# A change to a kernel

A Trainium2 kernel in raw Bass for eight cores. Each change is traced through the code before it is run; then its result is given, and at the end why.

## The inputs

From the reference program:

~~~python
kernel_name = 'mk_seq_postln_d1_jaxref_r8_28b925'
_drawn_inputs = setup_inputs
def setup_inputs(seed: int=0):
    np.random.seed(seed)
    _w = jnp.asarray
    def _L0_attn_setup():
        import math
        import jax, jax.numpy as jnp
        import numpy as np
        B, T, C, H = (8, 128, 128, 16)
        HD = C // H
        key = jax.random.key(seed)
        ks = jax.random.split(key, 7)
        return {'x': jax.random.normal(ks[0], (B, T, C), dtype=jnp.float32), 'Wattn': jax.random.normal(ks[1], (C, 3 * C), dtype=jnp.float32) * 0.02, 'battn': jax.random.normal(ks[2], (3 * C,), dtype=jnp.float32) * 0.02, 'Wproj': jax.random.normal(ks[3], (C, C), dtype=jnp.float32) * 0.02, 'bproj': jax.random.normal(ks[4], (C,), dtype=jnp.float32) * 0.02, 'embk': jax.random.normal(ks[5], (T, HD), dtype=jnp.float32) * 0.02, 'embv': jax.random.normal(ks[6], (T, HD), dtype=jnp.float32) * 0.02}
    _L0_attn_in = _L0_attn_setup()
    def _L0_ffn_setup():
        import jax, jax.numpy as jnp
        import numpy as np
        B, S, H, I, E_ROUTED, TOP_K = (8, 256, 128, 256, 8, 2)
        def _expert(x, Wg, Wu, Wd):
            return jax.nn.silu(x @ Wg.T) * (x @ Wu.T) @ Wd.T
        key = jax.random.key(seed)
        ks = jax.random.split(key, 9)
        s = 0.02
        return {'x': jax.random.normal(ks[0], (B, S, H), dtype=jnp.float32), 'Wg_s': jax.random.normal(ks[1], (I, H), dtype=jnp.float32) * s, 'Wu_s': jax.random.normal(ks[2], (I, H), dtype=jnp.float32) * s, 'Wd_s': jax.random.normal(ks[3], (H, I), dtype=jnp.float32) * s, 'Wg': jax.random.normal(ks[4], (E_ROUTED, I, H), dtype=jnp.float32) * s, 'Wu': jax.random.normal(ks[5], (E_ROUTED, I, H), dtype=jnp.float32) * s, 'Wd': jax.random.normal(ks[6], (E_ROUTED, H, I), dtype=jnp.float32) * s, 'Wr': jax.random.normal(ks[7], (E_ROUTED, H), dtype=jnp.float32) * s, 'rb': jnp.zeros((E_ROUTED,), dtype=jnp.float32)}
    _L0_ffn_in = _L0_ffn_setup()
    _d = {'L0_attn_x': _L0_attn_in['x'], 'L0_attn_Wattn': _L0_attn_in['Wattn'], 'L0_attn_battn': _L0_attn_in['battn'], 'L0_attn_Wproj': _L0_attn_in['Wproj'], 'L0_attn_bproj': _L0_attn_in['bproj'], 'L0_attn_embk': _L0_attn_in['embk'], 'L0_attn_embv': _L0_attn_in['embv'], 'L0_ffn_Wg_s': _L0_ffn_in['Wg_s'], 'L0_ffn_Wu_s': _L0_ffn_in['Wu_s'], 'L0_ffn_Wd_s': _L0_ffn_in['Wd_s'], 'L0_ffn_Wg': _L0_ffn_in['Wg'], 'L0_ffn_Wu': _L0_ffn_in['Wu'], 'L0_ffn_Wd': _L0_ffn_in['Wd'], 'L0_ffn_Wr': _L0_ffn_in['Wr'], 'L0_ffn_rb': _L0_ffn_in['rb']}
    _x0 = _d['L0_attn_x']
    _d['L0_attn_x'] = jax.random.normal(jax.random.fold_in(jax.random.key(seed), 1), (16, 256, 128), dtype=_x0.dtype)
    del _x0
    return _d
def setup_inputs(seed=0):
    import zlib
    import numpy as np
    out = dict(_drawn_inputs(seed))
    spreads = {'L0_ffn_rb': (0.0, 0.8)}
    factors = {'L0_attn_Wattn': 7.242,
     'L0_attn_battn': 8.0,
     'L0_attn_Wproj': 6.179,
     'L0_attn_bproj': 2.747,
     'L0_attn_embk': 8.0,
     'L0_attn_embv': 8.0,
     'L0_ffn_Wg_s': 6.703,
     'L0_ffn_Wu_s': 6.509,
     'L0_ffn_Wd_s': 6.449,
     'L0_ffn_Wg': 8.0,
     'L0_ffn_Wu': 8.0,
     'L0_ffn_Wd': 8.0,
     'L0_ffn_Wr': 8.0}
    for name, (base, spread) in spreads.items():
        noise = np.random.default_rng([zlib.crc32(name.encode()), seed]).standard_normal(out[name].shape)
        drawn = base * np.exp(spread * noise) if base else spread * noise
        out[name] = jnp.asarray(drawn.astype(out[name].dtype))
    for name, factor in factors.items():
        out[name] = (out[name] * factor).astype(out[name].dtype)
    return out
~~~

## The kernel

This version passes the check below. Parts that the changes do not touch are left out, as marked.

~~~python
from contextlib import ExitStack
import concourse.bass as bass
from concourse import mybir
ALU = mybir.AluOpType
ACT = mybir.ActivationFunctionType
AX = mybir.AxisListType
F32 = mybir.dt.float32
F16 = mybir.dt.float16
BF16 = mybir.dt.bfloat16
I32 = mybir.dt.int32
CORES = 8
P = 128
EPS = 1e-5
H = 16
class LayerNorm:
    STEPS = 10
    ROOT_BITS = float(0x5f3759df - (1 << 22))
    def __init__(self, sb, name, rows):
        self.rows = rows
        self.stats = sb(name + "_stats", [P, rows, 6], F32)
        self.mean_var = sb(name + "_mean_var", [P, rows, 2], F32)
        work = sb(name + "_work", [P, 4, rows], F32)
        self.half, self.root, self.prod, self.square = (work[:, i, :] for i in range(4))
    def before(self, step):
        made = [self.rows, self.rows, 1, 1, 1, 1, 1, 2, 2, 1]
        return sum(made[:step])
    def count(self):
        return self.before(self.STEPS)
# ... lines 29 to 61 left out
def layer_norm_apply(nc, dve, root_ready, value, dst, src, w, done):
    dve.wait_ge(root_ready, value)
    for i in range(w.rows):
        nc.vector.tensor_scalar(dst[:, i, :], src[:, i, :], w.mean_var[:, i, 0:1], w.root[:, i:i + 1], ALU.subtract,
                                ALU.mult).then_inc(done, 1)
def attention_and_experts(nc, x, first, Wkv, xT1, bv, Wp, bp, ekrows, evrows, Wup, Wdn, WrT, rb,
                          ident_in, masks_in, quad_mask_in, seld_in, causal_in, tri_in, out):
    B, T, C = x.shape
    D = C // H
    REL = T - P
    G = T // 8
    PAIRS = G // 2
    SCALE = 1.0 / float(D) ** 0.5
    QUADS = H // 4
    E1, I = Wup.shape[2], Wup.shape[3]
    E = E1 - 1
    TILES = B * T // P
    CH = T // P
    TOK = T
    UNITS = 2 * E1
    SUMS = E1 * CH
    RANK = 5
    LAG, KEPT = 4, 10
    HELD = 5
    FLUSH = 1
    assert B == 2 and C == P and T == 2 * P and D == 8 and I == 2 * P
    ctx = ExitStack()
    with ctx:
        def sem(name):
            return ctx.enter_context(nc.semaphore(name))
        def sb(name, shape, dt):
            return ctx.enter_context(nc.sbuf_tensor(name, shape, dt))
# ... lines 94 to 97 left out
        wdnh = sb("wdnh", [P, E1, 2, C], F16)
        wdnl = sb("wdnl", [P, E1, 2, C], F16)
# ... lines 100 to 112 left out
        ln2 = [LayerNorm(sb, f"ln2_{c}", CH) for c in range(B)]
        eps_col = sb("eps_col", [P, 1], F32)
        std = sb("std", [P, CH], F32)
# ... lines 116 to 123 left out
        weight = [sb(f"weight{c}", [P, CH, E1], F32) for c in range(B)]
# ... lines 125 to 138 left out
        ESW = T + 8
# ... lines 140 to 156 left out
        WB = [P * (g // (G // 2) + 1) for g in range(G)]
        PB = [sum(WB[:g]) for g in range(G)]
# ... lines 159 to 163 left out
        S = [ctx.enter_context(nc.psum_tensor(f"S{i}", [P, 512], F32)) for i in range(4)]
        TB = [ctx.enter_context(nc.psum_tensor(f"TB{i}", [P, 512], F32)) for i in range(3)]
        XB = ctx.enter_context(nc.psum_tensor("XB", [P, 512], F32))
        by_unit = qbd[:, :, :, :].rearrange("p a g c -> p (a g c)").bitcast(F32)
        acc = [by_unit[:, TOK * c:TOK * (c + 1)].rearrange("p (i c) -> p i c", i=CH) for c in range(0, 2)]
        res = [by_unit[:, TOK * c:TOK * (c + 1)].rearrange("p (i c) -> p i c", i=CH) for c in range(2, 4)]
        sg = [by_unit[:, TOK * i:TOK * (i + 1)] for i in range(4, 4 + HELD)]
        hid = [by_unit[:, TOK * i:TOK * (i + 1)] for i in range(4 + HELD, 4 + 2 * HELD)]
        hidh, hidl = ([quads[:, TOK * i:TOK * (i + 1)] for i in range(at, at + KEPT)] for at in (0, KEPT))
        SEL = TB + [XB]
        GU, DB = TB + S[0:2], S[2:4]
        rows = XB[:, 0:2 * C].rearrange("p (i c) -> p i c", i=2)
        LG = XB[:, T:T + TILES * E]
        qd = [nc.dram_tensor(f"qd{m}", [2, D, H, (T // 2, T)[m]], F16, kind="Internal").ap() for m in range(B)]
        qk_by_channel = [nc.dram_tensor(f"{name}_by_channel", [2, P, T], F16, kind="Internal").ap() for name in "qk"]
        y1d = [nc.dram_tensor(f"y1d{n}", [H // 4, P, T], F32, kind="Internal").ap() for n in range(B)]
        rdend = [nc.dram_tensor(f"rdend{n}", [H, T], F32, kind="Internal").ap() for n in range(B)]
        Z2_ROW = H * 2 * 4 * 8
        Y2_BLOCK = 32 * Z2_ROW + 4 * 8
        y2d = [nc.dram_tensor(f"y2d{n}", [4, Y2_BLOCK], F32, kind="Internal").ap() for n in range(B)]
        def by_channel(n):
            src = y1d[n][0, 0, 0:1]
            return bass.AP(tensor=src.tensor, offset=src.offset, ap=[[T, D], [32 * T, H], [1, T]])
        def own_windows(n, a, half):
            src = y2d[n][2 * a, 4 * 8 * half:4 * 8 * half + 1]
            return bass.AP(tensor=src.tensor, offset=src.offset, ap=[[2 * 4 * 8, D * H], [D * Z2_ROW + 8, 8], [1, 8]])
        def by_window(y):
            return y[:, :].rearrange("p (w a j) -> p a w j", a=2, j=8)
        def turned_windows(y):
            return y[:, :].rearrange("p (a w j) -> p a w j", a=2, j=8)
# ... lines 194 to 256 left out
        x1_done = sem("x1_done")
        rden_done = sem("rden_done")
        ysum_done = [sem("ysum_by_vector"), sem("ysum_by_gpsimd")]
        yT_done = [sem("yT_by_vector"), sem("yT_by_gpsimd")]
        xpb_done = sem("xpb_done")
        proj_ready = sem("proj_ready")
        xturn_ready = sem("xturn_ready")
        xh_done = sem("xh_done")
        xl_done = sem("xl_done")
        logit_ready = sem("logit_ready")
        logit_done = sem("logit_done")
        half_turned = sem("half_turned")
        gate_done = sem("gate_done")
        rank_chain = sem("rank_chain")
        ones_done = sem("ones_done")
        up_ready = sem("up_ready")
        silu_done = sem("silu_done")
        hid_done = sem("hid_done")
        hi_done = sem("hidh_done")
        lo_done = sem("hidl_done")
        down_ready = sem("down_ready")
        acc_done = sem("acc_done")
        ln2_chain = sem("ln2_chain")
        eps_ready = sem("eps_ready")
        std_done = sem("std_done")
        root_done = sem("root_done")
        lo_v = sem("hidl_by_vector")
        fin_done = sem("fin_done")
        stored = sem("stored")
        ORDER = [15, 14, 13, 12, 11, 10, 1, 0, 9, 8, 3, 2, 7, 6, 5, 4]
        assert sorted(ORDER) == list(range(PAIRS))
        def bank(o, n):
            return S[(o + 2 * n) % 4]
        GROUPS = [(28, 1), (28, 0), (24, 1), (24, 0), (20, 1), (20, 0), (0, 0), (16, 1), (16, 0), (4, 0), (12, 0),
                  (8, 0)]
        SLOT = [[4, 5, 6, 7, 8, 9, 10, 11, 12, 13, None, None], [3, 4, 5, 6, 8, 9, 10, 11, 12, 13, None, None]]
        NG = len(GROUPS)
        PT1_LAST = 7
        BY_DVE = [[2, 4, 7, 9], [1, 3, 4, 5, 7, 9, 10]]
        BY_ACT = [[i for i in range(NG) if i not in by_dve] for by_dve in BY_DVE]
        Y_ORDER = list(range(4))
        Y_ACT = Y_ORDER[0::2]
        Y_DVE = Y_ORDER[1::2]
        GP = G // 4
        PIECES = [3, 2, 0, 1]
        PIECE_AT = [0, 4, 6, 12]
        def count(g, gs):
            return sum(1 for j in gs if j <= g)
        def y_bank(i, n):
            if i < 2:
                return bank(i, n)
            return bank(2 + i % 2, n) if n else TB[i % 2]
        def y_ready_wait(eng, n, i):
            eng.wait_ge(y_ready, n * len(Y_ORDER) + Y_ORDER.index(i) + 1)
        def y_out_wait(eng, n, i):
            if i in Y_ACT:
                eng.wait_ge(y_out_a, n * len(Y_ACT) + Y_ACT.index(i) + 1)
            else:
                eng.wait_ge(y_out_v, n * len(Y_DVE) + Y_DVE.index(i) + 1)
        def group_out_wait(eng, n, g):
            done, by = (tr_out_a, BY_ACT) if g in BY_ACT[n] else (tr_out_v, BY_DVE)
            eng.wait_ge(done, sum(map(len, by[:n])) + count(g, by[n]))
        def spare_unit(n):
            return {B * E1 - 3: B * UNITS - HELD, B * E1 - 2: B * UNITS - HELD + 1}.get(n)
        def down_bank(n):
            spare = spare_unit(n)
            return DB[n % 2] if spare is None else GU[spare % HELD]
        def by_head(part, g0, groups):
            return (qbd[:, part, g0:g0 + groups, :].rearrange("p g (h t) -> p g h t", h=H),
                    qs[0][:, part, 8 * g0:8 * (g0 + groups)].rearrange("p (g t) -> p g t", t=8).unsqueeze(2)
                    .broadcast_to([P, groups, H, 8]),
                    masks[:, 0, :].rearrange("p (h t) -> p h t", h=H).unsqueeze(1).broadcast_to([P, groups, H, 8]))
        def by_token(m, p):
            return (q2[m][:, p * GP:p * GP + GP, :].rearrange("p g (h t) -> p g h t", h=H),
                    q2rep[m][:, :, 8 * p * GP:8 * (p + 1) * GP].rearrange("p h (g t) -> p g h t", t=8),
                    masks[:, 1, :].rearrange("p (h t) -> p h t", h=H).unsqueeze(1).broadcast_to([P, GP, H, 8]))
        def by_quad_head(quad):
            return (q_quad[:, quad, :, :].rearrange("p g (h t) -> p g h t", t=8),
                    q_spread[:, quad, :].rearrange("p (g t) -> p g t", t=8).unsqueeze(2).broadcast_to([P, G, 4, 8]),
                    quad_mask[:, :].rearrange("p (h t) -> p h t", t=8).unsqueeze(1).broadcast_to([P, G, 4, 8]))
        def normalise(ops, eng, n):
            eng.wait_ge(y1_back[n], 32)
            eng.wait_ge(y2_back[n], 4 * 16)
            ops.tensor_tensor(turned_windows(yT2[n]), by_window(yT1[n]), turned_windows(yT2[n]),
                              ALU.add).then_inc(ysum_done[n], 1)
            eng.wait_ge(ysum_done[n], 1)
            ops.tensor_tensor(by_window(yT1[n]), turned_windows(yT2[n]), by_window(rden[n]),
                              ALU.mult).then_inc(yT_done[n], 1)
        block = ctx.enter_context(nc.Block())
        @block.sync
        def _(sp):
            def spill_q(m):
                sp.wait_ge(qlo_done, m + 1)
                for a in range(2):
                    sp.dma_start(qd[m][a].rearrange("d h t -> h d t"),
                                 qs[m][:, a, 0:qd[m].shape[3]]).then_inc(q_spill[m], 16)
            def spread_q(m):
                sp.wait_ge(q_spill[m], 32)
                src = qd[m].rearrange("a d h t -> (a d) (h t)")
                sp.dma_start(q2rep[m][:, :, :].rearrange("p h t -> p (h t)"),
                             src.unsqueeze(1).broadcast_to([2 * D, 8, src.shape[1]])).then_inc(q2rep_in[m], 16)
            def spill_quads(i, part_done, src, spilled):
                sp.wait_ge(*part_done)
                sp.dma_start(qk_by_channel[i].rearrange("a c t -> c a t"), src[:, :, :]).then_inc(spilled, 16)
            def spread_quads(i, parts, dst, spilled, landed):
                sp.wait_ge(spilled, 16)
                for part, a in enumerate(parts):
                    sp.dma_start(dst[32 * part:32 * part + 32, :, :],
                                 qk_by_channel[i][a].rearrange("(q c) t -> c q t", q=QUADS)).then_inc(landed, 16)
            def spill_y1(n):
                y_out_wait(sp, n, 0)
                y_out_wait(sp, n, 1)
                sp.dma_start(y1d[n].rearrange("j p t -> p j t"), z1[:, :, :]).then_inc(y1_spill[n], 16)
            def back_y1(n):
                sp.wait_ge(y1_spill[n], 16)
                sp.dma_start(yT1[n][:, :], by_channel(n)).then_inc(y1_back[n], 16)
            def spill_rden(n):
                sp.wait_ge(sums_out, n + 1)
                sp.dma_start(rdend[n].rearrange("h (g t) -> g h t", t=8),
                             sums_turned[n][:, :].rearrange("g (h t) -> g h t", t=8)).then_inc(rden_spill[n], 16)
            def spread_rden(n):
                sp.wait_ge(rden_spill[n], 16)
                sp.dma_start(rden[n][:, :], rdend[n].unsqueeze(0).broadcast_to([D, H, T])).then_inc(y1_back[n], 16)
            def spill_y2(n):
                y_out_wait(sp, n, 2)
                y_out_wait(sp, n, 3)
                for quad in range(4):
                    at = slice(32 * quad, 32 * quad + 32)
                    sp.dma_start(y2d[n][quad, 0:32 * Z2_ROW].rearrange("(p f) -> p f", p=32),
                                 z2[at, :, :, :].rearrange("p h w j -> p (h w j)")).then_inc(y2_spill[n][quad // 2], 16)
            def back_y2(n):
                for a in range(2):
                    sp.wait_ge(y2_spill[n][a], 32)
                    for half in range(2):
                        at = P * a + T // 4 * half
                        sp.dma_start(yT2[n][:, at:at + T // 4].rearrange("p (w j) -> p w j", j=8),
                                     own_windows(n, a, half)).then_inc(y2_back[n], 16)
            def load_xb(n):
                sp.dma_start(xb[n][:, :, :], x[n].rearrange("(i p) c -> p i c", p=P)).then_inc(xb_in[n], 16)
# ... lines 396 to 413 left out
            sp.dma_start(evw[:, :, :, :, :].rearrange("p b j r d -> p (b j r d)"), evrows).then_inc(ev_in, 16)
            load_xb(0)
            load_xb(1)
            sp.dma_start(bp_bc[:, :], bp.partition_broadcast(P)).then_inc(bp_in, 16)
            sp.dma_start(wp[:, :], Wp).then_inc(wp_in, 16)
            sp.dma_start(wr32[:, :], WrT).then_inc(router_in, 16)
            sp.dma_start(rb_bc[:, :], rb.partition_broadcast(P)).then_inc(router_in, 16)
            sp.dma_start(tri[:, :, :].rearrange("p a b -> p (a b)"), tri_in).then_inc(router_in, 16)
            spill_rden(0)
            spill_y1(0)
            spread_rden(0)
            back_y1(0)
            spill_y2(0)
            back_y2(0)
            spill_rden(1)
            spill_y1(1)
            spread_rden(1)
            back_y1(1)
            spill_y2(1)
            back_y2(1)
            o = out.rearrange("b (i p) c -> p (b i) c", p=P)
            for c in range(B):
                sp.wait_ge(fin_done, (c + 1) * CH)
                sp.dma_start(o[:, c * CH:c * CH + CH, :], res[c][:, :, :]).then_inc(stored, 16)
            sp.wait_ge(stored, 16 * B)
        @block.gpsimd
        def _(pool):
            for base, width in ((0, P), (PB[G // 2], 2 * P)):
                by_group = prob[:, base:base + G // 2 * width].rearrange("p (g w) -> p g w", w=width)
                for part in range(2):
                    g = part * G // 4
                    nc.gpsimd.memset(by_group[:, g:g + G // 4, width - P + 8 * g + 16:width], 0.0).then_inc(prob_zeroed, 1)
            def residual(n):
                pool.wait_ge(xb_in[n], 16)
                nc.gpsimd.tensor_tensor(xpb[n][:, :, :], xb[n][:, :, :],
                                        bp_bc[:, :].unsqueeze(1).broadcast_to([P, 2, C]), ALU.add).then_inc(xpb_done, 1)
            def split_weights(i, hi, lo):
                pool.wait_ge(w32_in[i], 16)
                nc.gpsimd.tensor_copy(hi, w32[:, i % 2, :]).then_inc(w_hi_done, 1)
                pool.wait_ge(w_hi_done, i + 1)
                nc.gpsimd.tensor_tensor(lo, w32[:, i % 2, :], hi, ALU.subtract).then_inc(w_lo_done, 1)
            def load_weights(i, src):
                if i >= 2:
                    pool.wait_ge(w_lo_done, i - 1)
                pool.dma_start(w32[:, i % 2, :], src).then_inc(w32_in[i], 16)
            pool.wait_ge(k_spread_in, 4 * 16)
            pool.wait_ge(q2rep_in[1], 16)
            pool.wait_ge(ev_in, 16)
            for w in range(2):
                load_weights(w, Wup[:, w, :, :].rearrange("p e i -> p (e i)"))
            pool.wait_ge(bp_in, 16)
            residual(0)
            pool.wait_ge(q2_done, 2 + len(PIECES))
            split_weights(0, wuph[:, 0, :, :].rearrange("p e i -> p (e i)"),
                          wupl[:, 0, :, :].rearrange("p e i -> p (e i)"))
            pool.wait_ge(router_in, 3 * 16)
            nc.gpsimd.tensor_copy(wrh[:, :], wr32[:, :]).then_inc(wr_done, 1)
            residual(1)
            pool.wait_ge(wr_done, 1)
            nc.gpsimd.tensor_tensor(wrl[:, :], wr32[:, :], wrh[:, :], ALU.subtract).then_inc(wr_done, 1)
            split_weights(1, wuph[:, 1, :, :].rearrange("p e i -> p (e i)"),
                          wupl[:, 1, :, :].rearrange("p e i -> p (e i)"))
            pool.wait_ge(y2_back[0], 4 * 16)
            load_weights(2, Wdn.rearrange("p e a c -> p (e a c)"))
            pool.wait_ge(x1_done, 2)
            split_weights(2, wdnh[:, :, :, :].rearrange("p e a c -> p (e a c)"),
                          wdnl[:, :, :, :].rearrange("p e a c -> p (e a c)"))
            def low(n):
                pool.wait_ge(hi_done, n + 1)
                nc.gpsimd.tensor_tensor(hidl[n % KEPT][:, :], hid[n % HELD][:, :], hidh[n % KEPT][:, :],
                                        ALU.subtract).then_inc(lo_done, 1)
            for n in range(B * UNITS):
                low(n)
                if n == 2 * PROJECT_AT - 4:
                    normalise(nc.gpsimd, pool, 1)
        @block.tensor
        def _(pe):
            def keep_warm(times):
                for _ in range(times):
                    nc.tensor.matmul(TB[2][:, 0:P], warm[:, :], warm[:, :], start=True, stop=True)
            def project_q(m, bank_):
                pe.wait_ge(xT_in[m], 16)
                nc.tensor.matmul(bank_, wq, xTb[m][:, :], start=True, stop=True).then_inc(q_ready, 1)
            def project_k(m, bank_):
                pe.wait_ge(wk_scaled, 1)
                nc.tensor.matmul(bank_, wk, xTb[m][:, :], start=True, stop=True).then_inc(k_ready, 1)
            def project_v(m, bank_):
                for i in range(2):
                    last = nc.tensor.matmul(bank_[:, C * i:C * i + C], xTb[m][:, P * i:P * i + P], wv, start=True,
                                            stop=True)
                last.then_inc(v_ready, 1)
            def select(s):
                g = G - 4 * (s + 1)
                if s == 3:
                    pe.wait_ge(qlo_done, 2)
                    pe.wait_ge(klo_done, 2)
                for a in range(2):
                    pe.wait_ge((qbdh_v, qbdl_v)[a], min(s, 2) + 1)
                    last = nc.tensor.matmul(SEL[s][64 * a:64 * a + 64, :], seld[:, :],
                                            qbd[:, a, g:g + 4, :].rearrange("p g c -> p (g c)"),
                                            start=True, stop=True, tile_position=(0, 64 * a))
                last.then_inc(sel_ready, 1)
            def by_head_wait(n, o):
                if n == 0 and o in PIECE_AT[2:]:
                    pe.wait_ge(qbdh_v, PIECE_AT.index(o) + 2)
                    pe.wait_ge(qbdl_v, PIECE_AT.index(o) + 2)
                elif n and o == 0:
                    pe.wait_ge(quad_v, QUADS)
                    pe.wait_ge(k_spread_in, 4 * 16)
            def by_token_wait(n, o):
                if n == 0 and o in (0, 2, 4, 8):
                    pe.wait_ge(sel_done, (0, 2, 4, 8).index(o) + 1)
                if o in PIECE_AT:
                    i = PIECE_AT.index(o)
                    if n or i >= 2:
                        pe.wait_ge(q2_done, 2 + i + 1 if n else i - 1)
            def scores(n, o):
                j = ORDER[o]
# ... lines 532 to 625 left out
            def turn_sums(n):
                pe.wait_ge(rden_done, n + 1)
                nc.tensor.transpose(TB[2][0:G, 0:P], sums[n][:, :], ident[:, :]).then_inc(sums_ready, 1)
            def project_out(n):
                if n == 0:
                    pe.wait_ge(v_done, 2)
                else:
                    pe.wait_ge(xl_done, n)
                    pe.wait_ge(logit_done, n)
                pe.wait_ge(wp_in, 16)
                pe.wait_ge(yT_done[n], 1)
                for i in range(2):
                    last = nc.tensor.matmul(XB[:, C * i:C * i + C], yT1[n][:, P * i:P * i + P], wp[:, :], start=(i == 0),
                                            stop=True, skip_group_check=True)
                last.then_inc(proj_ready, 1)
            def turn_rows(n):
                pe.wait_ge(x1_done, 2 * n + 2)
                for i in range(2):
                    last = nc.tensor.transpose(XB[:, P * i:P * i + P], acc[n][:, i, :], ident[:, :])
                last.then_inc(xturn_ready, 1)
            def router(c):
                pe.wait_ge(xl_done, c + 1)
                pe.wait_ge(wr_done, 2)
                for t in range(c * CH, c * CH + CH):
                    o = LG[:, E * t:E * t + E]
                    xh, xl = xTh[:, P * t:P * t + P], xTl[:, P * t:P * t + P]
                    nc.tensor.matmul(o, xh, wrh[:, :], start=(t == c * CH), stop=False, skip_group_check=True)
                    nc.tensor.matmul(o, xh, wrl[:, :], start=False, stop=False, skip_group_check=True)
                    end = nc.tensor.matmul(o, xl, wrh[:, :], start=False, stop=True, skip_group_check=True)
                end.then_inc(logit_ready, 1)
            pe.wait_ge(warm_ready, 1)
            keep_warm(26)
# ... lines 658 to 712 left out
            def up(c, u):
# ... lines 714 to 720 left out
                    pe.wait_ge(sums_out, 2)
                elif n >= len(TB):
                    y_out_wait(pe, 1, n - len(TB) + 2)
                xh, xl = xTh[:, c * TOK:c * TOK + TOK], xTl[:, c * TOK:c * TOK + TOK]
                for w in range(2):
                    b = GU[n % HELD][:, w * TOK:w * TOK + TOK]
                    wh, wl = (t[:, w, e, P * half:P * half + P] for t in (wuph, wupl))
                    nc.tensor.matmul(b, wh, xh, start=(w == 0), stop=False, skip_group_check=True)
                    nc.tensor.matmul(b, wh, xl, start=False, stop=False, skip_group_check=True)
                    end = nc.tensor.matmul(b, wl, xh, start=False, stop=True, skip_group_check=True)
                end.then_inc(up_ready, 1)
            def down(n):
                spare = spare_unit(n)
                if spare is not None:
                    pe.wait_ge(hid_done, spare + 1)
                elif n >= 2:
                    pe.wait_ge(acc_done, (n - 1 if n < B * E1 - 1 else n - 3) * CH)
                else:
                    y_out_wait(pe, 1, n)
                pe.wait_ge(w_lo_done, 3)
                e = n % E1
                for half in range(2):
                    pe.wait_ge(hi_done, 2 * n + half + 1)
                    pe.wait_ge(lo_done, 2 * n + half + 1)
                    for i in range(CH):
                        hh, hl = (t[(2 * n + half) % KEPT][:, P * i:P * i + P] for t in (hidh, hidl))
                        o = down_bank(n)[:, P * i:P * i + P]
                        nc.tensor.matmul(o, hh, wdnh[:, e, half, :], start=(half == 0 and i == 0), stop=False,
                                         skip_group_check=True)
                        nc.tensor.matmul(o, hh, wdnl[:, e, half, :], start=False, stop=False, skip_group_check=True)
                        end = nc.tensor.matmul(o, hl, wdnh[:, e, half, :], start=False, stop=(half == 1),
                                               skip_group_check=True)
                end.then_inc(down_ready, 1)
            pe.wait_ge(w_lo_done, 2)
            for c in range(B):
                for e in range(E1):
                    n = c * E1 + e
                    up(c, 2 * e)
                    if n >= LAG and not c * E1 <= n < c * (E1 + FLUSH):
                        down(n - LAG)
                    up(c, 2 * e + 1)
                    if e == 0:
                        router(c)
                    if c == 0 and e == PROJECT_AT:
                        project_out(1)
                    if c == 0 and e == TURN_AT:
                        turn_rows(1)
                for n in range((c + 1) * E1 - LAG, (c + 1) * E1 - LAG + (FLUSH, LAG)[c]):
                    down(n)
        @block.scalar
        def _(act):
            def bias_q(m):
                act.wait_ge(q_ready, m + 1)
                if m:
                    act.wait_ge(k_ready, m + 1)
                nc.scalar.activation(qs[m][:, 0, :], XB[:, 0:T], ACT.Identity, bias=bqk_col[:, 0:1]).then_inc(qhi_done, 1)
            def bias_k(m, kb):
                act.wait_ge(k_ready, m + 1)
                nc.scalar.activation(ks[m][:, 0, :], kb, ACT.Identity, bias=bks_col[:, 0:1]).then_inc(khi_done, 1)
            def exps(n, o):
                j = ORDER[o]
                act.wait_ge(max_done, n * PAIRS + o + 1)
                if n and o in (0, 12):
                    act.wait_ge(tr_ready, n * NG - (2 if o == 0 else 0))
                W2 = 16 * (j + 1)
                for a in range(2):
                    g = 2 * j + a
                    last = nc.scalar.activation(prob[:, PB[g]:PB[g] + W2], bank(o, n)[:, 256 * a:256 * a + W2],
                                                ACT.Exp, bias=nmax[:, g:g + 1], accum_out=sums[n][:, g:g + 1])
                last.then_inc(exp_done, 1)
            def turned(n, i):
                g0, blk = GROUPS[i]
                act.wait_ge(tr_ready, n * NG + i + 1)
                dst = pt1[:, P * (g0 - G // 2):P * (g0 - G // 2) + 512] if blk else pt0[:, P * g0:P * g0 + 512]
                nc.scalar.activation(dst, TB[i % 3][:, :], ACT.Copy).then_inc(tr_out_a, 1)
            def take_y(n, i):
                y_ready_wait(act, n, i)
                if i == 0:
                    if n:
                        act.wait_ge(y1_spill[n - 1], 16)
                    nc.scalar.activation(z1[:, 0:2, :], bank(0, n)[:, :], ACT.Copy).then_inc(y_out_a, 1)
                else:
                    if n:
                        for half in range(2):
                            act.wait_ge(y2_spill[n - 1][half], 32)
                    j0 = 4 * (i - 2)
                    nc.scalar.activation(z2[:, :, :, j0:j0 + 4].rearrange("p h w j -> p j w h"),
                                         y_bank(i, n)[:, :].rearrange("p (j w h) -> p j w h", j=4, w=8),
                                         ACT.Copy).then_inc(y_out_a, 1)
            def take_sums(n):
                act.wait_ge(sums_ready, n + 1)
                nc.scalar.activation(sums_turned[n][:, :], TB[2][0:G, 0:P], ACT.Copy).then_inc(sums_out, 1)
            def rows_hi(n):
                act.wait_ge(xturn_ready, n + 1)
                nc.scalar.activation(xTh[:, n * T:n * T + T], XB[:, 0:T], ACT.Copy).then_inc(xh_done, 1)
            def gates(c):
                act.wait_ge(logit_done, c + 1)
                nc.scalar.activation(half_turn[:, c * CH:c * CH + CH, :], logit[:, c * CH:c * CH + CH, :], ACT.Tanh,
                                     scale=0.5).then_inc(half_turned, 1)
                act.wait_ge(half_turned, c + 1)
                nc.scalar.activation(gate[:, c * CH:c * CH + CH, :], half_turn[:, c * CH:c * CH + CH, :], ACT.Copy,
                                     scale=0.5, bias=0.5).then_inc(gate_done, 1)
            act.wait_ge(nmax_ready, 1)
            nc.scalar.activation(nmax[:, 0:1], nmax[:, 0:1], ACT.Exp)
            act.wait_ge(xT_in[0], 16)
            bias_q(0)
            act.wait_ge(bks_ready, 1)
            bias_k(0, S[3][:, 0:T])
            bias_q(1)
            bias_k(1, XB[:, T:2 * T])
            act.wait_ge(prob_zeroed, 4)
            for n in range(B):
                for o in range(2 * n, PAIRS):
# ... lines 834 to 843 left out
                else:
                    act.wait_ge(eps_ready, 1)
                    nc.scalar.activation(silu_warm[:, :], eps_col[:, :], ACT.Silu)
                take_y(n, 0)
# ... lines 848 to 851 left out
            def silu(n):
                act.wait_ge(up_ready, n + 1)
                if n >= HELD:
                    act.wait_ge(hid_done, n - HELD + 1)
                nc.scalar.activation(sg[n % HELD][:, :], GU[n % HELD][:, 0:TOK], ACT.Silu).then_inc(silu_done, 1)
            def hidden_hi(n):
                act.wait_ge(hid_done, n + 1)
                if n >= KEPT:
                    act.wait_ge(down_ready, (n - KEPT) // 2 + 1)
                nc.scalar.activation(hidh[n % KEPT][:, :], hid[n % HELD][:, :], ACT.Copy).then_inc(hi_done, 1)
            for c in range(B):
                for n in range(c * UNITS, (c + 1) * UNITS):
                    silu(n)
                    if n == 2 * TURN_AT:
                        rows_hi(1)
                    if n % UNITS:
                        hidden_hi(n - 1)
                    if n % UNITS == 2:
                        gates(c)
                hidden_hi((c + 1) * UNITS - 1)
            act.wait_ge(eps_ready, 1)
            nc.scalar.activation(root_warm[:, :], eps_col[:, :], ACT.Sqrt)
            act.wait_ge(ln2_chain, ln2[0].count() + ln2[1].before(2))
            nc.scalar.activation(std[:, :], ln2[1].mean_var[:, :, 1], ACT.Sqrt, bias=eps_col[:, 0:1]).then_inc(std_done, 1)
        @block.vector
        def _(dve):
            def split_lo(to, hi, bank_, bias, done):
                nc.vector.scalar_tensor_tensor(out=to, in0=bank_, scalar=bias, in1=hi, op0=ALU.add,
                                               op1=ALU.subtract).then_inc(done, 1)
            def split_q_lo(m):
                dve.wait_ge(qhi_done, m + 1)
                if m:
                    dve.wait_ge(khi_done, m + 1)
                split_lo(qs[m][:, 1, :], qs[m][:, 0, :], XB[:, 0:T], bqk_col[:, 0:1], qlo_done)
            def split_k_lo(m, kb):
                dve.wait_ge(khi_done, m + 1)
                split_lo(ks[m][:, 1, :], ks[m][:, 0, :], kb, bks_col[:, 0:1], klo_done)
            def take_v(m, vb):
                dve.wait_ge(v_ready, m + 1)
                nc.vector.tensor_tensor(v1[m][:, :, :, 0:D],
                                        vb[:, 0:2 * C].rearrange("p (b h d) -> p b h d", b=2, h=H),
                                        bv_bc[:, :].rearrange("p (h d) -> p h d", h=H).unsqueeze(1)
                                        .broadcast_to([P, 2, H, D]), ALU.add).then_inc(v_done, 1)
            def q_by_head(g0, groups):
                nc.vector.tensor_tensor(*by_head(0, g0, groups), ALU.mult).then_inc(qbdh_v, 1)
                if g0 == G - 4:
                    dve.wait_ge(qlo_done, 1)
                nc.vector.tensor_tensor(*by_head(1, g0, groups), ALU.mult).then_inc(qbdl_v, 1)
            def quads(first_quad):
                dve.wait_ge(q_spread_in, 4 * 16)
                dve.wait_ge(quad_mask_ready, 16)
                for quad in range(first_quad, first_quad + 2):
                    nc.vector.tensor_tensor(*by_quad_head(quad), ALU.mult).then_inc(quad_v, 1)
            def q_by_token(m, p):
                dve.wait_ge(q2rep_in[m], 16)
                nc.vector.tensor_tensor(*by_token(m, p), ALU.mult).then_inc(q2_done, 1)
            def take_selected(s):
                g = G - 4 * (s + 1)
                dve.wait_ge(sel_ready, s + 1)
                nc.vector.tensor_tensor(q2[0][:, g:g + 4, :], SEL[s][:, :].rearrange("p (g c) -> p g c", g=4),
                                        masks[:, 1, :].unsqueeze(1).broadcast_to([P, 4, P]), ALU.mult).then_inc(sel_done, 1)
            def maxima(n, o):
                j = ORDER[o]
                W2 = 16 * (j + 1)
                dve.wait_ge(score_ready, n * PAIRS + o + 1)
                nc.vector.tensor_reduce(nmax[:, 2 * j:2 * j + 2],
                                        bank(o, n)[:, :].rearrange("p (a w) -> p a w", a=2)[:, :, 0:W2],
                                        AX.X, ALU.max, negate=True).then_inc(max_done, 1)
            def turned(n, i):
                g0, blk = GROUPS[i]
                dve.wait_ge(tr_ready, n * NG + i + 1)
                dst = pt1[:, P * (g0 - G // 2):P * (g0 - G // 2) + 512] if blk else pt0[:, P * g0:P * g0 + 512]
                nc.vector.tensor_copy(dst, TB[i % 3][:, :]).then_inc(tr_out_v, 1)
            def take_y(n, i):
# ... lines 926 to 930 left out
                else:
                    if n:
                        for half in range(2):
                            dve.wait_ge(y2_spill[n - 1][half], 32)
                    j0 = 4 * (i - 2)
                    nc.vector.tensor_copy(z2[:, :, :, j0:j0 + 4].rearrange("p h w j -> p j w h"),
                                          y_bank(i, n)[:, :].rearrange("p (j w h) -> p j w h", j=4, w=8)).then_inc(y_out_v, 1)
            def invert(n):
                dve.wait_ge(exp_done, (n + 1) * PAIRS)
                nc.vector.reciprocal(sums[n][:, :], sums[n][:, :]).then_inc(rden_done, 1)
            def first_norm_step(n, step):
                if step == 0:
                    dve.wait_ge(proj_ready, n + 1)
                    dve.wait_ge(xpb_done, n + 1)
                    nc.vector.tensor_tensor(xpb[n][:, :, :], rows, xpb[n][:, :, :], ALU.add).then_inc(residual_done, 1)
                elif step <= LayerNorm.STEPS:
                    layer_norm_step(nc, dve, ln_chain, n * ln[0].count(), xpb[n], lambda i: (residual_done, n + 1), ln[n],
                                    step - 1)
                else:
                    layer_norm_apply(nc, dve, ln_chain, (n + 1) * ln[0].count(), acc[n], xpb[n], ln[n], x1_done)
            def rows_lo(n):
                dve.wait_ge(xh_done, n + 1)
                nc.vector.tensor_tensor(xTl[:, n * T:n * T + T], XB[:, 0:T], xTh[:, n * T:n * T + T],
                                        ALU.subtract).then_inc(xl_done, 1)
            def add_bias(c):
                dve.wait_ge(logit_ready, c + 1)
                nc.vector.tensor_tensor(logit[:, c * CH:c * CH + CH, :],
                                        LG[:, E * CH * c:E * CH * (c + 1)].rearrange("p (t e) -> p t e", e=E),
                                        rb_bc[:, :].unsqueeze(1).broadcast_to([P, CH, E]), ALU.add).then_inc(logit_done, 1)
            nc.vector.memset(warm[:, :], 0.0).then_inc(warm_ready, 1)
            for c in range(B):
                nc.vector.memset(weight[c][:, :, 0:1], 1.0).then_inc(ones_done, 1)
            nc.vector.memset(eps_col[:, :], EPS).then_inc(eps_ready, 1)
            nc.vector.memset(nmax[:, :], 0.0).then_inc(nmax_ready, 1)
            for m in range(B):
                nc.vector.memset(v1[m][:, :, :, D:32], 0.0).then_inc(v_rest_ready, 1)
            nc.vector.memset(ekl[64:P, :], 0.0).then_inc(ek_ready, 1)
            dve.wait_ge(xT_in[0], 16)
            nc.vector.tensor_scalar(bks_col[:, :], bqk_col[:, 1:2], SCALE, None, ALU.mult).then_inc(bks_ready, 1)
            dve.wait_ge(wkv_in, 16)
            nc.vector.tensor_scalar(wk, wk, SCALE, None, ALU.mult).then_inc(wk_scaled, 1)
            dve.wait_ge(ek_in, 16)
            nc.vector.tensor_scalar(ekh[:, :], ek32[:, :], ek32[:, 0:1], None, ALU.subtract).then_inc(ek_ready, 1)
            split_q_lo(0)
            dve.wait_ge(masks_ready, 16)
# ... lines 976 to 1031 left out
            def hidden(n):
                dve.wait_ge(silu_done, n + 1)
                if n >= HELD:
                    dve.wait_ge(lo_done, n - HELD + 1)
                nc.vector.tensor_tensor(hid[n % HELD][:, :], sg[n % HELD][:, :], GU[n % HELD][:, TOK:2 * TOK],
                                        ALU.mult).then_inc(hid_done, 1)
            def add(n):
                c, e = n // E1, n % E1
                dve.wait_ge(down_ready, n + 1)
                if e == 0:
                    dve.wait_ge(rank_chain, (c + 1) * RANK)
                    dve.wait_ge(ones_done, 2)
                    dve.wait_ge(x1_done, 2 * c + 2)
                for i in range(CH):
                    if e:
                        dve.wait_ge(acc_done, (n - 1) * CH + i + 1)
                    nc.vector.scalar_tensor_tensor(out=acc[c][:, i, :], in0=down_bank(n)[:, P * i:P * i + P],
                                                   scalar=weight[c][:, i, e:e + 1], in1=acc[c][:, i, :],
                                                   op0=ALU.mult, op1=ALU.add).then_inc(acc_done, 1)
            def rank_step(c, step):
                mine = gate[:, c * CH:c * CH + CH, :].unsqueeze(3).broadcast_to([P, CH, E, E])
# ... lines 1053 to 1058 left out
                elif step == 2:
                    dve.wait_ge(rank_chain, c * RANK + 2)
                    nc.vector.tensor_tensor(eq, eq, tri[:, :, :].unsqueeze(1).broadcast_to([P, CH, E, E]),
                                            ALU.mult).then_inc(rank_chain, 1)
                elif step == 3:
                    dve.wait_ge(rank_chain, c * RANK + 3)
                    nc.vector.tensor_reduce(rank[:, :, :], ahead[:, :, :, :, :].rearrange("p t e k f -> p t e (k f)"), AX.X,
                                            ALU.add).then_inc(rank_chain, 1)
                elif step == 4:
                    dve.wait_ge(rank_chain, c * RANK + 4)
                    nc.vector.scalar_tensor_tensor(out=weight[c][:, :, 1:E1], in0=rank[:, :, :], scalar=1.5,
                                                   in1=gate[:, c * CH:c * CH + CH, :], op0=ALU.is_lt,
                                                   op1=ALU.mult).then_inc(rank_chain, 1)
            def finish_step(c, step):
                if step < LayerNorm.STEPS:
                    layer_norm_step(nc, dve, ln2_chain, c * ln2[0].count(), acc[c],
                                    lambda i: (acc_done, (c + 1) * SUMS - CH + i + 1), ln2[c], step)
                else:
                    layer_norm_apply(nc, dve, ln2_chain, (c + 1) * ln2[0].count(), res[c], acc[c], ln2[c], fin_done)
            def between(n, slot):
                c, e = n // E1, n % E1
                at = 3 * e + slot
                if at == 1:
                    add_bias(c)
                if 4 <= at < 4 + RANK:
                    rank_step(c, at - 4)
                if c == 0:
                    first = at - (3 * PROJECT_AT + 2)
                    if 0 <= first < 4:
                        for step in range(3 * first, 3 * first + 3):
                            first_norm_step(1, step)
                    if at == 3 * TURN_AT:
                        rows_lo(1)
                if c == 1:
                    first = at - (3 * (LAG - 1) + 1)
                    if 0 <= first <= LayerNorm.STEPS:
                        finish_step(0, first)
            for c in range(B):
                for e in range(E1):
                    n = c * E1 + e
                    hidden(2 * n)
                    between(n, 0)
                    if n >= LAG and not c * E1 <= n < c * (E1 + FLUSH):
                        add(n - LAG)
                    between(n, 1)
                    hidden(2 * n + 1)
                    between(n, 2)
                for n in range((c + 1) * E1 - LAG, (c + 1) * E1 - LAG + (FLUSH, LAG)[c]):
                    add(n)
            for step in range(2):
                finish_step(1, step)
            dve.wait_ge(std_done, 1)
            nc.vector.reciprocal(ln2[1].root, std[:, :]).then_inc(root_done, 1)
            layer_norm_apply(nc, dve, root_done, 1, res[1], acc[1], ln2[1], fin_done)
PROJECT_AT, TURN_AT = 5, 8
def build_program(inputs):
    nc = bass.Bass("TRN2", target_bir_lowering=False)
    args = {name: nc.dram_tensor(f"in_{name}", shape, mybir.dt.from_np(dtype), kind="ExternalInput").ap()
            for name, (shape, dtype) in inputs.items()}
    out = nc.dram_tensor("out_0", inputs["x"][0], F32, kind="ExternalOutput").ap()
    attention_and_experts(nc, *args.values(), out)
    return nc
def kernel(L0_attn_x, L0_attn_Wattn, L0_attn_battn, L0_attn_Wproj, L0_attn_bproj, L0_attn_embk,
           L0_attn_embv, L0_ffn_Wg_s, L0_ffn_Wu_s, L0_ffn_Wd_s, L0_ffn_Wg, L0_ffn_Wu, L0_ffn_Wd,
           L0_ffn_Wr, L0_ffn_rb):
    import ml_dtypes
    import numpy as np
    from concourse.bass_utils import run_bass_kernel_spmd
    f = lambda a: np.ascontiguousarray(np.asarray(a))
    x = f(L0_attn_x)
    B, T, C = x.shape
    mine = B // CORES
    E = L0_ffn_Wr.shape[0]
    bqkv = f(L0_attn_battn)
    last = L0_attn_embk.shape[0] - 1
    p = np.arange(128)
    dist = np.clip((p[:64, None] % 8) + T - 8 - np.arange(T + 8), 0, last)
    ekrows = np.tile(f(L0_attn_embk)[dist, p[:64, None] // 8], (2, 1))
# ... lines 1137 to 1164 left out
    for core in range(CORES):
# ... lines 1166 to 1173 left out
~~~

## The check

Each version is built for the chip and then run in the instruction-level simulator with its race detector on. The run must end, and the outputs must be finite and agree with the reference within bounds. A version can fail by a data race, a semaphore race, a deadlock, NaN or inf, wrong values, a read of memory that it has not written, or a refusal by the build. The simulator fills memory that was never written with NaN and refuses most reads of bytes that still belong to an earlier tile.

## Change 1, to the kernel above

~~~diff
--- before.py
+++ after.py
@@ -275,6 +275,7 @@
         hi_done = sem("hidh_done")
         lo_done = sem("hidl_done")
         down_ready = sem("down_ready")
+        last_down = sem("last_down_by_row_tile")
         acc_done = sem("acc_done")
         ln2_chain = sem("ln2_chain")
         eps_ready = sem("eps_ready")
@@ -432,10 +433,12 @@
             spill_y2(1)
             back_y2(1)
             o = out.rearrange("b (i p) c -> p (b i) c", p=P)
-            for c in range(B):
-                sp.wait_ge(fin_done, (c + 1) * CH)
-                sp.dma_start(o[:, c * CH:c * CH + CH, :], res[c][:, :, :]).then_inc(stored, 16)
-            sp.wait_ge(stored, 16 * B)
+            sp.wait_ge(fin_done, CH)
+            sp.dma_start(o[:, 0:CH, :], res[0][:, :, :]).then_inc(stored, 16)
+            for i in range(CH):
+                sp.wait_ge(fin_done, CH + i + 1)
+                sp.dma_start(o[:, CH + i:CH + i + 1, :], res[1][:, i:i + 1, :]).then_inc(stored, 16)
+            sp.wait_ge(stored, 16 * (1 + CH))
         @block.gpsimd
         def _(pool):
             for base, width in ((0, P), (PB[G // 2], 2 * P)):
@@ -739,18 +742,27 @@
                     y_out_wait(pe, 1, n)
                 pe.wait_ge(w_lo_done, 3)
                 e = n % E1
-                for half in range(2):
-                    pe.wait_ge(hi_done, 2 * n + half + 1)
-                    pe.wait_ge(lo_done, 2 * n + half + 1)
+                def product(half, i):
+                    hh, hl = (t[(2 * n + half) % KEPT][:, P * i:P * i + P] for t in (hidh, hidl))
+                    o = down_bank(n)[:, P * i:P * i + P]
+                    nc.tensor.matmul(o, hh, wdnh[:, e, half, :], start=(half == 0 and i == 0), stop=False,
+                                     skip_group_check=True)
+                    nc.tensor.matmul(o, hh, wdnl[:, e, half, :], start=False, stop=False, skip_group_check=True)
+                    return nc.tensor.matmul(o, hl, wdnh[:, e, half, :], start=False, stop=(half == 1),
+                                            skip_group_check=True)
+                if n < B * E1 - 1:
+                    for half in range(2):
+                        pe.wait_ge(hi_done, 2 * n + half + 1)
+                        pe.wait_ge(lo_done, 2 * n + half + 1)
+                        for i in range(CH):
+                            end = product(half, i)
+                    end.then_inc(down_ready, 1)
+                else:
+                    pe.wait_ge(hi_done, 2 * n + 2)
+                    pe.wait_ge(lo_done, 2 * n + 2)
                     for i in range(CH):
-                        hh, hl = (t[(2 * n + half) % KEPT][:, P * i:P * i + P] for t in (hidh, hidl))
-                        o = down_bank(n)[:, P * i:P * i + P]
-                        nc.tensor.matmul(o, hh, wdnh[:, e, half, :], start=(half == 0 and i == 0), stop=False,
-                                         skip_group_check=True)
-                        nc.tensor.matmul(o, hh, wdnl[:, e, half, :], start=False, stop=False, skip_group_check=True)
-                        end = nc.tensor.matmul(o, hl, wdnh[:, e, half, :], start=False, stop=(half == 1),
-                                               skip_group_check=True)
-                end.then_inc(down_ready, 1)
+                        product(0, i)
+                        product(1, i).then_inc(last_down, 1)
             pe.wait_ge(w_lo_done, 2)
             for c in range(B):
                 for e in range(E1):
@@ -871,8 +883,10 @@
                 hidden_hi((c + 1) * UNITS - 1)
             act.wait_ge(eps_ready, 1)
             nc.scalar.activation(root_warm[:, :], eps_col[:, :], ACT.Sqrt)
-            act.wait_ge(ln2_chain, ln2[0].count() + ln2[1].before(2))
-            nc.scalar.activation(std[:, :], ln2[1].mean_var[:, :, 1], ACT.Sqrt, bias=eps_col[:, 0:1]).then_inc(std_done, 1)
+            for i in range(CH):
+                act.wait_ge(ln2_chain, ln2[0].count() + 2 * i + 2)
+                nc.scalar.activation(std[:, i:i + 1], ln2[1].mean_var[:, i, 1:2], ACT.Sqrt,
+                                     bias=eps_col[:, 0:1]).then_inc(std_done, 1)
         @block.vector
         def _(dve):
             def split_lo(to, hi, bank_, bias, done):
@@ -1103,13 +1117,26 @@
                     between(n, 1)
                     hidden(2 * n + 1)
                     between(n, 2)
-                for n in range((c + 1) * E1 - LAG, (c + 1) * E1 - LAG + (FLUSH, LAG)[c]):
+                for n in range((c + 1) * E1 - LAG, (c + 1) * E1 - LAG + (FLUSH, LAG - 1)[c]):
                     add(n)
-            for step in range(2):
-                finish_step(1, step)
-            dve.wait_ge(std_done, 1)
-            nc.vector.reciprocal(ln2[1].root, std[:, :]).then_inc(root_done, 1)
-            layer_norm_apply(nc, dve, root_done, 1, res[1], acc[1], ln2[1], fin_done)
+            last = ln2[1]
+            for i in range(CH):
+                n, at = B * E1 - 1, ln2[0].count() + 2 * i
+                dve.wait_ge(last_down, i + 1)
+                dve.wait_ge(acc_done, (n - 1) * CH + i + 1)
+                nc.vector.scalar_tensor_tensor(out=acc[1][:, i, :], in0=down_bank(n)[:, P * i:P * i + P],
+                                               scalar=weight[1][:, i, E:E1], in1=acc[1][:, i, :],
+                                               op0=ALU.mult, op1=ALU.add).then_inc(acc_done, 1)
+                dve.wait_ge(acc_done, n * CH + i + 1)
+                nc.vector.bn_stats(last.stats[:, i, :], acc[1][:, i, :]).then_inc(ln2_chain, 1)
+                dve.wait_ge(ln2_chain, at + 1)
+                nc.vector.bn_aggr(last.mean_var[:, i, :], last.stats[:, i, :]).then_inc(ln2_chain, 1)
+            for i in range(CH):
+                dve.wait_ge(std_done, i + 1)
+                nc.vector.reciprocal(last.root[:, i:i + 1], std[:, i:i + 1]).then_inc(root_done, 1)
+                dve.wait_ge(root_done, i + 1)
+                nc.vector.tensor_scalar(res[1][:, i, :], acc[1][:, i, :], last.mean_var[:, i, 0:1], last.root[:, i:i + 1],
+                                        ALU.subtract, ALU.mult).then_inc(fin_done, 1)
 PROJECT_AT, TURN_AT = 5, 8
 def build_program(inputs):
     nc = bass.Bass("TRN2", target_bir_lowering=False)
~~~

### Trace

1. The diff, in order.
 - New semaphore `last_down`.
 - SP tail: the store of `res[1]` is split per row tile, with waits on `fin_done` at 2, 3 and 4, and a final `stored` wait at 48.
 - PE `down(n)`: a helper `product(half, i)`. For n < B*E1-1 the order is as before with `down_ready`. For the last n the order is i outer, half inner, with `last_down` incremented per i.
 - ACT tail: `std` is computed per column, after `ln2_chain` waits at count+2 and count+4.
 - DVE tail: the last `add` is taken out of the loop and fused per i with `bn_stats` and `bn_aggr`. Then per i come the reciprocal and the final `tensor_scalar` into `res[1]`.
 - Buffers: `acc[1]`, `res[1]`, `ln2[1]`, `std`, and the PSUM bank behind `down_bank(17)`.

2. Constants. `wr32` and `Wup` give E = 8 and E1 = 9, so B*E1-1 = 17, CH = 2, UNITS = 18, and hidden units run 0..35. `LayerNorm.count()` with rows = 2 is 2+2+1+1+1+1+1+2+2+1 = 14, and `before(2)` = 4.

3. SP tail. `layer_norm_apply` for `res[0]` raises `fin_done` to 2, which is the first wait. The new DVE loop raises it to 3 after row tile 0 and 4 after row tile 1. All four increments come from DVE, whose queue is strict FIFO. Slice `o[:, 2+i:3+i, :]` has shape [128, 1, 128], as does `res[1][:, i:i+1, :]`. Three DMAs of 16 make 48 = 16*(1+CH), and nothing waits at an intermediate value of `stored`. This closes.

4. Counts on `down_ready`. It now ends at 17 (n = 0..16). Its waiters are `add(n)` with n+1, now at most 17 because the last loop is range(14, 17), and `hidden_hi(n)` with (n-10)//2+1, at most (35-10)//2+1 = 13. Nothing waits for 18, so no deadlock comes from here.

5. PE readiness of the last product. It waits for `hi_done` ≥ 36 and `lo_done` ≥ 36. Both series have 36 increments in program order on one engine each, so unit 34 is covered too. The slots are 34%10 = 4 and 35%10 = 5. Bank reuse: `spare_unit(17)` is None, so `down_bank(17)` = DB[1] = S[3]. Its previous user is n = 13, because n = 15 goes to a spare GU bank. The wait `acc_done` ≥ (17-3)*2 = 28 covers adds 0..13. This closes.

6. Does the changed accumulation order break the sums? The issue order is (half 0, i 0), (half 1, i 0), (half 0, i 1), (half 1, i 1). Only the very first matmul has `start` true. By the Trainium skill's PSUM page it clears the written-bits of the whole 2 KiB bank in the written quadrants. Columns 0:128 then accumulate over six matmuls. Columns 128:256 still have clear bits when (0, 1) arrives without `start`, so it overwrites, and the rest add. The values are right.

7. ln2 chain. After `finish_step(0, ...)` the semaphore stands at 14. DVE i = 0: stats 15, wait 15, aggr 16. For i = 1: stats 17, wait 17, aggr 18. ACT waits 14+2 = 16 and 18, matching the aggr completions. ACT reads `mean_var[:, 0, 1:2]` while DVE may write `mean_var[:, 1, :]`, which is disjoint. `std` column i is written by ACT before `std_done` reaches i+1, where DVE reads it. `root[:, i]` is guarded by `root_done` ≥ i+1. The final op's `mean_var` read is ordered through aggr, `ln2_chain`, ACT and `std_done`. The last add raises `acc_done` to 35 then 36, and the wait n*CH+i+1 = 35, 36 guards `bn_stats`. `weight[1][:, i, 8:9]` is expert column e = 8, as before. All scalars are [P, 1] SBUF operands. These close.

8. The remaining question is whether DVE may read one half of the last bank while PE still writes the other. PE lines:
 `product(0, i)`
 `product(1, i).then_inc(last_down, 1)`
 For i = 0 the output is S[3][:, 0:128]. `last_down` becomes 1 when the third matmul of `product(1, 0)` completes. PE does not pause there: the next trip immediately issues six matmuls into S[3][:, 128:256].
 DVE lines:
 `dve.wait_ge(last_down, i + 1)`
 `in0=down_bank(n)[:, P * i:P * i + P]`
 At i = 0 the wait is for 1, and the read is S[3][:, 0:128].

9. Are those two halves in different banks? `S` is `nc.psum_tensor(f"S{i}", [P, 512], F32)`: 512*4 = 2048 bytes, exactly one bank. Columns 0:128 are bytes 0..511 and columns 128:256 are bytes 512..1023 of the same bank, over all 128 partitions and so all four quadrants. The Trainium skill's PSUM page says a TensorE write and a VectorE read on one bank and quadrant at the same time collide even at disjoint columns, and that guarding must be by bank, not by address.

10. Could another wait hold DVE back? Its second wait is `acc_done` ≥ 16*2+1 = 33, met by its own `add(16)`. That add needs only `down_ready` ≥ 17, incremented before `down(17)` begins. Nothing ties the i = 0 read to `last_down` ≥ 2. On the PE side, nothing between `product(1, 0)` and `product(0, 1)` waits for `acc_done` ≥ 35. The two accesses are therefore unordered in both directions. In time they also meet: DVE is normally parked at `last_down` ≥ 1 while PE has six N=128 matmuls left.

11. How did the earlier form avoid this? `down_ready` was incremented only after all twelve matmuls, so both reads followed every write to the bank. The earlier printed lines guard XB the same way: `bias_q(1)` waits for `k_ready` because K is written in the other half of XB. At i = 1 the new code is safe, since PE has finished.

12. Weighing. Counts, values, SP stores and the norm chain close. One fault stands: DVE's read of S[3][:, 0:128] after `last_down` = 1, against PE's writes to S[3][:, 128:256], in one PSUM bank with no order between them. It involves no overlap of bytes, but it is a bank conflict the check counts as a race, and it is met before any output is compared. The forecast is a data race through a PSUM bank conflict.

Verdict before the run: it fails with a data race (chance of passing: 5 in 100).

### Result

The version failed with a data race.

~~~text
PsumBankConflict: PSUM bank conflict (core 0): DVE READ(S3) and the earlier PE WRITE(S3) both use PSUM bank 3, partitions 0-31, and nothing orders them: the earlier instruction is PE instruction #1174 and engine DVE is only synchronized with PE instructions through #1168.
Prior Instruction I-1727 :  PE Matmult out=[dt.float32@S3_set+128:[[512, 128], [1, 128]]] in=[dt.float16@wdnh_set+2176:[[2304, 128], [1, 128]], dt.float16@quads_set+3968:[[6144, 128], [1, 128]]] start_tensor_calc=False stop_tensor_calc=True tile_size=(128, 128) tile_position=(0, 0)  update:S[last_down_by_row_tile]++1
Current Instruction I-2593 : DVE TensorScalarPtr out=[dt.float32@qbd_set+256:[[4096, 128], [1, 128]]] in=[dt.float32@S3_set:[[512, 128], [1, 128]], dt.float32@weight1_set+8:[[18, 128], [1, 1]], dt.float32@qbd_set+256:[[4096, 128], [1, 128]]] op0=AluOpType.mult reverse0=False op1=AluOpType.add reverse1=False apply_transpose=False is_tensor_scalar_addr=False is_scalar_tensor_tensor=True is_tensor_tensor_scan=False negate_second_output=False  update:S[acc_done]++1
~~~

## Trying a fix

Steps 8 to 10 found it. PE #1174 ends `product(1, 1)` in S3 at +128; #1168, six matmuls earlier, ends `product(1, 0)`, all that `last_down` ≥ 1 covers. Row tile 1 needs another bank: S[0], unit 33's `GU[3]`, is idle once `hi_done` reaches 36.

~~~diff
--- before.py
+++ after.py
@@ -323,4 +323,6 @@
             spare = spare_unit(n)
             return DB[n % 2] if spare is None else GU[spare % HELD]
+        def last_bank(i):
+            return GU[(B * UNITS - HELD + 2) % HELD] if i else down_bank(B * E1 - 1)
         def by_head(part, g0, groups):
             return (qbd[:, part, g0:g0 + groups, :].rearrange("p g (h t) -> p g h t", h=H),
@@ -745,6 +747,7 @@
                 def product(half, i):
                     hh, hl = (t[(2 * n + half) % KEPT][:, P * i:P * i + P] for t in (hidh, hidl))
-                    o = down_bank(n)[:, P * i:P * i + P]
-                    nc.tensor.matmul(o, hh, wdnh[:, e, half, :], start=(half == 0 and i == 0), stop=False,
+                    final = n == B * E1 - 1
+                    o = (last_bank(i) if final else down_bank(n))[:, P * i:P * i + P]
+                    nc.tensor.matmul(o, hh, wdnh[:, e, half, :], start=(half == 0 and (i == 0 or final)), stop=False,
                                      skip_group_check=True)
                     nc.tensor.matmul(o, hh, wdnl[:, e, half, :], start=False, stop=False, skip_group_check=True)
@@ -1125,5 +1128,5 @@
                 dve.wait_ge(last_down, i + 1)
                 dve.wait_ge(acc_done, (n - 1) * CH + i + 1)
-                nc.vector.scalar_tensor_tensor(out=acc[1][:, i, :], in0=down_bank(n)[:, P * i:P * i + P],
+                nc.vector.scalar_tensor_tensor(out=acc[1][:, i, :], in0=last_bank(i)[:, P * i:P * i + P],
                                                scalar=weight[1][:, i, E:E1], in1=acc[1][:, i, :],
                                                op0=ALU.mult, op1=ALU.add).then_inc(acc_done, 1)
~~~

DVE reads S[3] while PE writes only S[0]; the S[0] read follows `last_down` = 2. `hi_done` ≥ 36 follows `silu(33)` and, through `hid_done`, `hidden(33)`, so S[0] is free. Its columns carry written-bits from `up`, hence the second `start`; S[3] keeps its own. No count or allocation changes. The remaining risk is a fault in the per-row norm tail, which the run had not reached; its counts closed in the trace. Chance of passing: 91 in 100.

The patched version passed the check.

The pass bears out the bank conflict as the only fault that the check finds, and the norm tail and stores also ran clean. The version was not run on a chip. The patch cures it: row tile 1 has its own bank, so the first read may still overlap the second tile's matmuls, and no wait is added. It gives up nothing of the change. The second `start` was not tested alone.

## Why change 1 failed

The deciding rule, in the Trainium skill's PSUM page and enforced by the check, is that engines are kept apart by bank and quadrant, not by address. Before the change, `down_ready` rose only after all twelve matmuls of the last product, so both reads followed every write to the bank.

A chip would be harmed if the accesses meet in time: the same page reports `PSUM_COLLISION` and wrong data for colliding readers, even at disjoint columns.

The trace in hindsight. The forecast of the trace was right. Steps 8 to 10 decided it: the first signal releases DVE while six matmuls into the same bank remain, and no other wait orders them.

Recounted, these hold: `down_ready` ends at 17, the bank reuse wait is (17-3)*2 = 28, `acc_done` reaches 33 before the first fused add needs it, and `count()` is 14.

Step 7 takes `ln2_chain` = 14 from `made`, while the body of `layer_norm_step` is left out. The patched version's pass supports this, because it keeps those waits. The same pass supports the closures of steps 3 to 5. Step 6's order of matmuls was kept, but its shared bank was replaced, so the pass does not test its argument about clear bits in columns 128:256.

To carry over. When one completion signal for a PSUM bank is split into one signal per column range, check whether the producer still writes that bank, in the quadrants that are read, after the first signal. If it does, hold the read until the producer's last write there, or hold the producer's later writes until that read has completed, or give the later range another bank with its own `start`, and order its writes after that bank's last reader.
